# A change to a kernel

A Trainium2 kernel in raw Bass. Each change is traced through the code before it is run; then its result is given, and at the end why.

## The reference

~~~python
import numpy as np
import jax
import jax.numpy as jnp
def _softmax(x, axis=-1):
    return jax.nn.softmax(x, axis=axis)
def _gelu(x):
    return jax.nn.gelu(x, approximate=True)
def _silu(x):
    return jax.nn.silu(x)
def _sigmoid(x):
    return jax.nn.sigmoid(x)
def _layernorm(x, axis=-1, eps=1e-05):
    m = jnp.mean(x, axis=axis, keepdims=True)
    v = jnp.var(x, axis=axis, keepdims=True)
    return (x - m) / jnp.sqrt(v + eps)
def _scatter_add(tgt, idx, src, axis=0):
    return tgt.at[idx].add(src)
def _segment_sum(src, seg, n):
    return jax.ops.segment_sum(src, seg, n)
kernel_name = 'mk_gnn_preln_d2_gnn_r16_e65abf'
def setup_inputs(seed: int=0):
    np.random.seed(seed)
    _w = jnp.asarray
    def _rec_inputs():
        import jax
        import jax.numpy as jnp
        _gk = jax.random.key(seed)
        x = -0.000202 + 1 * jax.random.normal(jax.random.fold_in(_gk, 1), (3125, 128), jnp.float32)
        _s = jax.random.randint(jax.random.fold_in(_gk, 2), (50000,), 0, 3125, jnp.int32)
        _d = jax.random.randint(jax.random.fold_in(_gk, 3), (50000,), 0, 3125, jnp.int32)
        _loop = jnp.arange(3125, dtype=jnp.int32)
        src = jnp.concatenate([_s, _d, _loop])
        dst = jnp.concatenate([_d, _s, _loop])
        _o = jnp.argsort(dst, stable=True)
        src = src[_o]
        dst = dst[_o]
        edge_type_4 = jax.random.randint(jax.random.fold_in(_gk, 14), (103125,), 0, 4, jnp.int32)
        return (x, src, dst, edge_type_4)
    x, src, dst, edge_type_4 = _rec_inputs()
    def _L0_gnn_setup():
        import jax, jax.numpy as jnp
        import numpy as np
        N_NODES = 3125
        N_EDGES = 37500
        IN_DIM = 128
        HOP_NUM = 10
        ALPHA = 0.1
        key = jax.random.key(seed)
        k_h, k_d, k_r, k_src, k_dst = jax.random.split(key, 5)
        h = jax.random.normal(k_h, (N_NODES, IN_DIM), dtype=jnp.float32)
        d = jax.random.uniform(k_d, (N_NODES,), dtype=jnp.float32)
        layer_reg = jax.random.uniform(k_r, (HOP_NUM,), dtype=jnp.float32)
        src = jax.random.randint(k_src, (N_EDGES,), 0, N_NODES, dtype=jnp.int64)
        dst = jax.random.randint(k_dst, (N_EDGES,), 0, N_NODES, dtype=jnp.int64)
        return {'h': h, 'd': d, 'layer_reg': layer_reg, 'src': src, 'dst': dst}
    _L0_gnn_all = _L0_gnn_setup()
    _L0_gnn_in = {k: v for k, v in _L0_gnn_all.items() if k in ('layer_reg',)}
    del _L0_gnn_all
    def _L1_gnn_setup():
        import jax, jax.numpy as jnp
        import numpy as np
        N_NODES = 3125
        N_EDGES = 37500
        DIM = 128
        N_EDGE_TYPES = 4
        N_STEPS = 4
        def _gru_cell(x, h, w_ih, w_hh, b_ih, b_hh):
            gi = x @ w_ih.T + b_ih
            gh = h @ w_hh.T + b_hh
            i_r, i_z, i_n = jnp.split(gi, 3, axis=-1)
            h_r, h_z, h_n = jnp.split(gh, 3, axis=-1)
            r = jax.nn.sigmoid(i_r + h_r)
            z = jax.nn.sigmoid(i_z + h_z)
            n = jnp.tanh(i_n + r * h_n)
            return (1.0 - z) * n + z * h
        def _step(embedding, src, dst, etype, W_msg, b_msg, w_ih, w_hh, b_ih, b_hh):
            n = embedding.shape[0]
            m = (embedding @ W_msg.T + b_msg).reshape(n, N_EDGE_TYPES, DIM)
            q = m[src, etype]
            r = jax.ops.segment_sum(q, dst, num_segments=n)
            return _gru_cell(r, embedding, w_ih, w_hh, b_ih, b_hh)
        key = jax.random.key(seed)
        ks = jax.random.split(key, 9)
        bound = 1.0 / np.sqrt(DIM)
        return {'embedding': jax.random.normal(ks[0], (N_NODES, DIM), dtype=jnp.float32), 'edge_uv': jax.random.randint(ks[1], (2, N_EDGES), 0, N_NODES, dtype=jnp.int64), 'edge_type': jax.random.randint(ks[2], (N_EDGES,), 0, N_EDGE_TYPES, dtype=jnp.int64), 'W_msg': jax.random.uniform(ks[3], (DIM * N_EDGE_TYPES, DIM), jnp.float32, -bound, bound), 'b_msg': jax.random.uniform(ks[4], (DIM * N_EDGE_TYPES,), jnp.float32, -bound, bound), 'w_ih': jax.random.uniform(ks[5], (3 * DIM, DIM), jnp.float32, -bound, bound), 'w_hh': jax.random.uniform(ks[6], (3 * DIM, DIM), jnp.float32, -bound, bound), 'b_ih': jax.random.uniform(ks[7], (3 * DIM,), jnp.float32, -bound, bound), 'b_hh': jax.random.uniform(ks[8], (3 * DIM,), jnp.float32, -bound, bound)}
    _L1_gnn_all = _L1_gnn_setup()
    _L1_gnn_in = {k: v for k, v in _L1_gnn_all.items() if k in ('W_msg', 'b_msg', 'w_ih', 'w_hh', 'b_ih', 'b_hh')}
    del _L1_gnn_all
    return {'x': x, 'src': src, 'dst': dst, 'edge_type_4': edge_type_4, 'L0_gnn_layer_reg': _L0_gnn_in['layer_reg'], 'L1_gnn_W_msg': _L1_gnn_in['W_msg'], 'L1_gnn_b_msg': _L1_gnn_in['b_msg'], 'L1_gnn_w_ih': _L1_gnn_in['w_ih'], 'L1_gnn_w_hh': _L1_gnn_in['w_hh'], 'L1_gnn_b_ih': _L1_gnn_in['b_ih'], 'L1_gnn_b_hh': _L1_gnn_in['b_hh']}
def reference(x, src, dst, edge_type_4, L0_gnn_layer_reg, L1_gnn_W_msg, L1_gnn_b_msg, L1_gnn_w_ih, L1_gnn_w_hh, L1_gnn_b_ih, L1_gnn_b_hh):
    import jax
    import jax.numpy as jnp
    def _L0_gnn_ref(h, d, layer_reg, src, dst):
        import jax, jax.numpy as jnp
        import numpy as np
        N_NODES = 3125
        N_EDGES = 37500
        IN_DIM = 128
        HOP_NUM = 10
        ALPHA = 0.1
        e = d[dst] * d[src]
        feat = h
        for i in range(HOP_NUM):
            msg = feat[src] * e[:, None]
            agg = jax.ops.segment_sum(msg, dst, num_segments=N_NODES)
            feat_p = agg * (1.0 - ALPHA) + ALPHA * h
            r = layer_reg[i]
            feat = feat_p * r + (1.0 - r) * feat
        return feat
    def _L1_gnn_ref(embedding, edge_uv, edge_type, W_msg, b_msg, w_ih, w_hh, b_ih, b_hh):
        import jax, jax.numpy as jnp
        import numpy as np
        N_NODES = 3125
        N_EDGES = 37500
        DIM = 128
        N_EDGE_TYPES = 4
        N_STEPS = 4
        def _gru_cell(x, h, w_ih, w_hh, b_ih, b_hh):
            gi = x @ w_ih.T + b_ih
            gh = h @ w_hh.T + b_hh
            i_r, i_z, i_n = jnp.split(gi, 3, axis=-1)
            h_r, h_z, h_n = jnp.split(gh, 3, axis=-1)
            r = jax.nn.sigmoid(i_r + h_r)
            z = jax.nn.sigmoid(i_z + h_z)
            n = jnp.tanh(i_n + r * h_n)
            return (1.0 - z) * n + z * h
        def _step(embedding, src, dst, etype, W_msg, b_msg, w_ih, w_hh, b_ih, b_hh):
            n = embedding.shape[0]
            m = (embedding @ W_msg.T + b_msg).reshape(n, N_EDGE_TYPES, DIM)
            q = m[src, etype]
            r = jax.ops.segment_sum(q, dst, num_segments=n)
            return _gru_cell(r, embedding, w_ih, w_hh, b_ih, b_hh)
        src, dst = (edge_uv[0], edge_uv[1])
        for _ in range(N_STEPS):
            embedding = _step(embedding, src, dst, edge_type, W_msg, b_msg, w_ih, w_hh, b_ih, b_hh)
        return embedding
    edge_index = jnp.stack([src, dst])
    deg = jnp.maximum(jax.ops.segment_sum(jnp.ones(dst.shape, jnp.float32), dst, num_segments=3125), 1.0)
    deg_isqrt = deg ** (-0.5)
    h = jnp.maximum(_layernorm(x, axis=-1), 0.0)
    x = x + _L0_gnn_ref(h, deg_isqrt, L0_gnn_layer_reg, src, dst)
    h = jnp.maximum(_layernorm(x, axis=-1), 0.0)
    x = x + _L1_gnn_ref(h, edge_index, edge_type_4, L1_gnn_W_msg, L1_gnn_b_msg, L1_gnn_w_ih, L1_gnn_w_hh, L1_gnn_b_ih, L1_gnn_b_hh)
    return x
_drawn_inputs = setup_inputs
def setup_inputs(seed=0):
    import zlib
    import numpy as np
    out = dict(_drawn_inputs(seed))
    spreads = {}
    factors = {}
    for name, (base, spread) in spreads.items():
        noise = np.random.default_rng([zlib.crc32(name.encode()), seed]).standard_normal(out[name].shape)
        drawn = base * np.exp(spread * noise) if base else spread * noise
        out[name] = jnp.asarray(drawn.astype(out[name].dtype))
    for name, factor in factors.items():
        out[name] = (out[name] * factor).astype(out[name].dtype)
    return out
~~~

## The kernel

This version passes the check below. Parts that the changes do not touch are left out, as marked.

~~~python
from contextlib import ExitStack
import concourse.bass as bass
from concourse import mybir
DT = mybir.dt
F32, F16, F8, I32, U8 = DT.float32, DT.float16, DT.float8e4, DT.int32, DT.uint8
ALU = mybir.AluOpType
ACT = mybir.ActivationFunctionType
AX = mybir.AxisListType
ds = bass.ds
N = 3125
E = 103125
F = 128
TILES = 25
Q = N // TILES
CH = 125
NCH = E // CH
ROWS = 75
PER = NCH // ROWS
W = 8
QB = Q + 1
PAD = NCH + W + 7
CA = TILES * TILES
TYPES = 4
HOPS = 10
STEPS = 4
ALPHA = 0.1
EPS = 1e-5
ONE = 1024
UNIT = 512.0
BOUND = 11.4
EMB = 2048.0
LEAST = 2.0 ** -20
MAGIC = 12582912.0
SIZES = [4, 4, 4, 4, 3, 3, 3]
START = [sum(SIZES[:k]) for k in range(7)]
BLOCKS = len(SIZES)
BLOCK_OF = [k for k, n in enumerate(SIZES) for _ in range(n)]
AHEAD = 4
LAG = 21
RING = 5
PS0 = 12
DIGITS = 5
LOADS = (TYPES + 1) * DIGITS
BIG = CA * 128
TILE_BYTES = TILES * 128
LO, MANY, LOWBITS = 0, QB, 0x03030303
LANES, LANE = 3, 9
KP = 228
KQ = 1024
BQ = 8
NB = 16
BLOCK_BYTES = CA * BQ
BASE_EXPONENT = 117
TWOS, NIBBLES = 0x33333333, 0x0f0f0f0f
BANKS = 8
class Chain:
    def __init__(self, eng, sem):
        self.eng, self.sem, self.base, self.k = eng, sem, 0, 0
    def __call__(self, ins):
        self.k += 1
        ins.then_inc(self.sem, 1)
        self.eng.wait_ge(self.sem, self.base + self.k)
    def loop(self, i, per):
        self.start, self.per = self.base + self.k, per
        self.base, self.k = self.start + i * per, 0
    def done(self, count):
        assert self.k == self.per, (self.k, self.per)
        self.base, self.k = self.start + count * self.per, 0
def build(nc, x, src, dst, edge_type, layer_reg, w_msg, b_msg, w_ih, w_hh, b_ih, b_hh, out):
    scr_mm = nc.dram_tensor("chunk_minmax", (2, NCH), F32).ap()
    scr_win = nc.dram_tensor("windows", (2, QB), I32).ap()
    packed_dram = nc.dram_tensor("packed_counts", (128, NB, BLOCK_BYTES), U8).ap()
    x2_dram = nc.dram_tensor("x_after_hops", (Q, TILES * F), F32).ap()
    digits_dram = nc.dram_tensor("digit_counts", (LOADS, 128, BIG), U8).ap()
    ctx = ExitStack()
    with ctx:
        def sb(name, shape, dt, where=None):
            return (where or ctx).enter_context(nc.sbuf_tensor(name, shape, dt))
        def sem(name):
            return ctx.enter_context(nc.semaphore(name))
        big1 = sb("big1", [128, BIG], U8)
# ... lines 82 to 128 left out
        windows = sb("windows_row", [1, 2 * QB], I32)
# ... lines 130 to 135 left out
        with ExitStack() as b:
            keys = sb("keys", [128, PAD], F32, b)
            tab = sb("tab", [128, 2, PAD], F16, b)
            win = sb("win", [128, 2, 2, W], F32, b)
            win_p = sb("win_p", [128, 2, W], F16, b)
            win_x = sb("win_x", [128, 3], F32, b)
            hot_pair = sb("hot_pair", [128, 2, W, KP], F16, b)
            hot_pair_x = sb("hot_pair_x", [128, KP], F16, b)
            hot_place = sb("hot_place", [128, 2, 128, W], F16, b)
            hot_place_x = sb("hot_place_x", [128, 128], F16, b)
            iota_pair = sb("iota_pair", [128, KP], F16, b)
            iota_place = sb("iota_place", [128, 128, W], F16, b)
            q_off = sb("q_off", [128, QB], F32, b)
            stat_x = sb("stat_x", [128, TILES, 6], F32, b)
# ... lines 150 to 164 left out
        with ExitStack() as b:
            words = sb("words", [128, 2, KP, BQ], I32, b)
            packed = sb("packed", [128, 2, BLOCK_BYTES], U8, b)
            dig = sb("dig", [128, 3, BLOCK_BYTES // 4], I32, b)
        with ExitStack() as b:
            edge_i = sb("edge_i", [128, 3, PER * CH], I32, b)
            edge_p = sb("edge_p", [128, 3, PER * CH], F32, b)
# ... lines 172 to 201 left out
            tab_f = sb("tab_f", [128, PAD], F32, b)
# ... lines 203 to 207 left out
        ps = ctx.enter_context(nc.psum_tensor("ps", [128, 8, 512], F32))
# ... lines 209 to 217 left out
        s_bnd, s_bndr = sem("message_bound_made"), sem("message_bound_shared")
        s_sq, s_sqr = sem("variance_made"), sem("root_made")
        s_prep = sem("staging_free")
        s_wst, s_hot, s_hot_used = sem("window_staged"), sem("onehots_made"), sem("onehots_used")
        s_xs_g = sem("extra_weighed")
        s_xs, s_more, s_more_used = sem("extra_staged"), sem("extra_made"), sem("extra_used")
        s_taken, s_bytes, s_digits = sem("counts_taken"), sem("lanes_parted"), sem("digits_summed")
        s_iota_g = sem("general_iota_made")
# ... lines 226 to 229 left out
        s_packed = [sem("packed_stored_even"), sem("packed_stored_odd")]
# ... lines 231 to 293 left out
        def _(pool):
            pool.memset(ident[:, :], 0.0).then_inc(s_const, 1)
            pool.wait_ge(s_const, 1)
            pool.affine_select(out=ident[:, :], in_=ident[:, :], compare_op=ALU.not_equal, fill=1.0, base=0,
                               pattern=[[-1, 128]], channel_multiplier=1).then_inc(s_const, 1)
            pool.iota(chunk[:, :], [[1, NCH]], base=0, channel_multiplier=0,
                      allow_small_or_imprecise_dtypes=True).then_inc(s_const, 1)
            pool.iota(q25[:, :], [[TILES - 1, 2]], base=0, channel_multiplier=TILES,
                      allow_small_or_imprecise_dtypes=True).then_inc(s_const, 1)
            pool.iota(iota_pair[:, :], [[1, KP]], base=0, channel_multiplier=0,
                      allow_small_or_imprecise_dtypes=True).then_inc(s_const, 1)
            pool.iota(iota_place[:, :, :], [[1, 128], [0, W]], base=0, channel_multiplier=0,
                      allow_small_or_imprecise_dtypes=True).then_inc(s_const, 1)
            pool.iota(q_off[:, :], [[KQ, QB]], base=0, channel_multiplier=0,
                      allow_small_or_imprecise_dtypes=True).then_inc(s_const, 1)
            pool.memset(ones16[:, :], 1.0).then_inc(s_const, 1)
            pool.memset(onesf[:, :], 1.0).then_inc(s_const, 1)
# ... lines 311 to 314 left out
            def stage(n, q, b, hot, staged):
                lo = pool.value_load(windows[0:1, ds(q, 1)], min_val=0, max_val=NCH)
                pool.wait_ge(hot, W * n + W)
                pool.tensor_tensor(win[0:CH, b, 0, :], keys[0:CH, ds(lo, W)], q_off[0:CH, ds(q, 1)].broadcast_to([CH, W]), ALU.subtract)
                pool.tensor_copy(win[0:CH, b, 1, :], tab[0:CH, 1, ds(lo, W)])
                pool.tensor_copy(win_p[0:CH, b, :], tab[0:CH, 0, ds(lo, W)]).then_inc(staged, 1)
            with pool.Fori(0, Q // 2) as i:
                stage(2 * i, 2 * i, 0, s_hot, s_wst)
                stage(2 * i + 1, 2 * i + 1, 1, s_hot, s_wst)
            stage(Q - 1, Q - 1, 0, s_hot, s_wst)
            def share_largest():
                pool.wait_ge(s_dm, 1)
                pool.partition_all_reduce(w_all, w_max[:, :], 128, bass.bass_isa.ReduceOp.max).then_inc(s_dmr, 1)
# ... lines 328 to 331 left out
            with pool.If(over_any > 0):
                pool.wait_ge(s_tables, 1)
                pool.iota(iota_pair_g[:, :], [[1, CA + 1]], base=0, channel_multiplier=0,
                          allow_small_or_imprecise_dtypes=True).then_inc(s_iota_g, 1)
                with pool.Fori(0, LOADS) as load:
                    with pool.Fori(0, QB // 2) as i:
                        for b in range(2):
                            stage(QB * load + 2 * i + b, 2 * i + b, b, s_hot_g, s_wst_g)
# ... lines 340 to 358 left out
        def _(act):
# ... lines 360 to 368 left out
            def root(n):
                act.wait_ge(s_sq, n)
                act.activation(rs[0:Q, 1, :], rs[0:Q, 0, :], ACT.Sqrt).then_inc(s_sqr, 1)
# ... lines 372 to 390 left out
            def summed(q, register, more_used):
                act.reg_add(register, register, act.value_load(windows[0:1, ds(q + MANY, 1)], min_val=0, max_val=NCH))
                act.wait_ge(more_used, act.snap(register))
            def evacuate(blk, b, j):
                q = BQ * blk + j
                act.wait_ge(s_hot_used, W * q + 3 * W)
                summed(q, extras, s_more_used)
                act.activation(words[:, b, :, j], ps[:, j, 0:KP], ACT.Copy, scale=float(ONE)).then_inc(s_taken, 1)
            def part_lanes(blk, turn, b, last):
                act.wait_ge(s_taken, last + 1 + BANKS)
                act.wait_ge(s_digits, blk + 1)
                act.wait_ge(s_packed[b], 16 * turn + 16)
                lanes = words[:, b, :, :].bitcast(U8).rearrange("p n (q l) -> p (n q) l", l=4)
                for l in range(LANES):
                    n = min(LANE, TILES - l * LANE) * TILES * BQ
                    at = l * LANE * TILES * BQ
                    ins = act.activation(packed[:, b, at:at + n], lanes[:, 0:n, l], ACT.Copy)
                ins.then_inc(s_bytes, 1)
            def block_of(turn, b, n):
                blk = 2 * turn + b
                act.wait_ge(s_bytes, blk + 1)
                for j in range(n):
                    evacuate(blk, b, j)
                part_lanes(blk, turn, b, BQ * blk + n - 1)
            with act.Fori(0, NB // 2 - 1) as i:
                block_of(i, 0, BQ)
                block_of(i, 1, BQ)
            block_of(NB // 2 - 1, 0, BQ)
            block_of(NB // 2 - 1, 1, Q - (NB - 1) * BQ)
            root(1)
            act.wait_ge(s_mean, 1)
            for c in range(TILES):
# ... lines 423 to 447 left out
            def high(s, first, last):
                for a in range(first, last):
                    act.wait_ge(s_mfull, TILES * s + a + 2)
                    act.activation(m_parts[0:Q, a, 0, :], m_full[0:Q, a % 2, :], ACT.Copy).then_inc(s_hi, 1)
            def emb_high(first, n):
                act.activation(emb_parts[:, 0, ds(first, n), :], emb[:, ds(first, n), :], ACT.Copy, scale=EMB).then_inc(s_eh, 1)
# ... lines 454 to 471 left out
                def next_step():
                    with act.If(s < STEPS - 1):
                        high(s + 1, 0, 2)
# ... lines 475 to 488 left out
        def _(pe):
            def wait_alone(sem, value):
                pe.wait_ge(sem, value)
                pe.ldweights(ones16[:, :], tile_position=(0, 0))
# ... lines 493 to 511 left out
            pe.reg_mov(extras, 0)
            extras_g = pe.alloc_register("general_extras_seen")
            pe.reg_mov(extras_g, 0)
            pe.sem_inc(s_hot_used, 2 * W)
            pe.sem_inc(s_hot_used_g, W)
            def count(q, b, j):
                pe.wait_ge(s_taken, q + 1)
                for w in range(W):
                    pe.wait_ge(s_hot, W * q + w + 2 * W + 1)
                    pe.matmul(ps[:, j, 0:KP], hot_place[0:CH, b, :, w], hot_pair[0:CH, b, w, :],
                              start=w == 0, stop=w == W - 1, skip_group_check=True).then_inc(s_hot_used, 1)
                many = pe.value_load(windows[0:1, ds(q + MANY, 1)], min_val=0, max_val=NCH)
                with pe.If(many > 0):
                    with pe.Fori(0, many):
                        pe.reg_add(extras, extras, 1)
                        pe.wait_ge(s_more, pe.snap(extras))
                        pe.matmul(ps[:, j, 0:KP], hot_place_x[0:CH, :], hot_pair_x[0:CH, :],
                                  start=False, stop=False, skip_group_check=True).then_inc(s_more_used, 1)
            def count_general(n, q, b):
# ... lines 531 to 541 left out
                with pe.If(many > 0):
                    with pe.Fori(0, many):
# ... lines 544 to 547 left out
                        pe.matmul(second, hot_place_x[0:CH, :], hot_pair_g[0:CH, W, 512 - PS0:CA],
                                  start=False, stop=False, skip_group_check=True).then_inc(s_more_used_g, 1)
            with pe.Fori(0, NB - 1) as i:
                for j in range(BQ):
                    count(BQ * i + j, j % 2, j)
            for j in range(Q - (NB - 1) * BQ):
                count(BQ * (NB - 1) + j, j % 2, j)
            pe.wait_ge(s_digits, NB + 2)
            for c in range(TILES):
                for a in range(TILES):
# ... lines 558 to 581 left out
            def both(parts, a):
                return parts[0:Q, a, :, :].rearrange("p h f -> p (h f)")
# ... lines 584 to 617 left out
            def message(s, a):
                pe.wait_ge(s_mfull, TILES * s + max(a, 1))
                for n, (h, w) in enumerate(((0, 0), (0, 1), (1, 0))):
                    last = pe.matmul(ps[0:Q, 6 + a % 2, :], emb_parts[:, h, a, :], w_parts[:, w, :], start=n == 0, stop=n == 2)
                last.then_inc(s_m, 1)
# ... lines 623 to 626 left out
                def product(out, j, value, start, stop):
                    for m, (h, w) in enumerate(((0, 0), (0, 1), (1, 0))):
                        last = pe.matmul(out, g_parts[:, w, j * F:(j + 1) * F], value(h), start=start and m == 0, stop=stop and m == 2)
                    return last
                def r(h):
                    return r_parts[:, bank, h, 0:n]
# ... lines 633 to 661 left out
                def message_when_ready(s, a):
                    pe.wait_ge(s_el, BLOCKS * s + BLOCK_OF[a] + 1)
                    message(s, a)
# ... lines 665 to 676 left out
                    def block_gates(k):
                        gates(BLOCKS * s + k, SIZES[k] * Q, k % 2, lambda h: emb_parts[:, h, START[k]:START[k] + SIZES[k], :])
# ... lines 679 to 713 left out
        def _(dve):
            steps, steps_g = Chain(dve, s_dve), Chain(dve, s_dve_g)
            def step(ins):
                steps(ins)
            TS, STT, TT = dve.tensor_scalar, dve.scalar_tensor_tensor, dve.tensor_tensor
            def rsqrt(value, plus, to, n):
                root_of(value, plus)
                one_over_root(to, n)
            def root_of(value, plus):
                TS(rs[0:Q, 0, :], value, plus, None, ALU.add).then_inc(s_sq, 1)
# ... lines 724 to 730 left out
            def magnitude(ap, of, by):
                step(TS(ap, of, by, None, ALU.mult))
                step(STT(out=ap, in0=ap, scalar=-1.0, in1=ap, op0=ALU.mult, op1=ALU.max))
            dve.memset(keys[:, :], -1e6)
            step(dve.memset(tab[:, :, :], 0.0))
            target, source, kind = (edge_i[0:ROWS, j, :] for j in range(3))
            key, place, weight = (edge_p[0:ROWS, j, :] for j in range(3))
# ... lines 738 to 793 left out
            dve.wait_ge(s_wtr, 1)
            dve.sem_inc(s_prep, 1)
            dve.sem_inc(s_digits, 2)
            dve.sem_inc(s_hot, 2 * W)
            dve.sem_inc(s_hot_g, 2 * W)
            dve.sem_inc(s_digit_g, 2)
            dve.wait_ge(s_win_in, 16)
# ... lines 801 to 811 left out
            def onehots(q, b):
                many = dve.value_load(windows[0:1, ds(q + MANY, 1)], min_val=0, max_val=NCH)
                dve.wait_ge(s_wst, q + 1)
                dve.wait_ge(s_hot_used, W * q + W)
                TT(hot_place[0:CH, b, :, :], iota_place[0:CH, :, :],
                   win_p[0:CH, b:b + 1, :].broadcast_to([CH, 128, W]), ALU.is_equal)
                for w in range(W):
                    TS(hot_pair[0:CH, b, w, :], iota_pair[0:CH, :], win[0:CH, b, 0, w:w + 1],
                       win[0:CH, b, 1, w:w + 1], ALU.is_equal, ALU.mult).then_inc(s_hot, 1)
                with dve.If(many > 0):
                    lo = dve.value_load(windows[0:1, ds(q, 1)], min_val=0, max_val=NCH - 1)
                    with dve.Fori(0, many) as j:
                        dve.reg_add(made, made, 1)
                        dve.wait_ge(s_more_used, dve.snap(made))
                        col = nc.s_assert_within(lo + j + W, 0, PAD - 1)
                        TS(win_x[0:CH, 0:1], keys[0:CH, ds(col, 1)], q_off[0:CH, ds(q, 1)], None, ALU.subtract)
                        dve.tensor_copy(win_x[0:CH, 1:3], tab[0:CH, :, ds(col, 1)].rearrange("p j o -> p (j o)"))\
                           .then_inc(s_xs, 1)
                        dve.wait_ge(s_xs, dve.snap(made))
                        TS(hot_place_x[0:CH, :], iota_place[0:CH, :, 0], win_x[0:CH, 1:2], None, ALU.is_equal)
                        TS(hot_pair_x[0:CH, :], iota_pair[0:CH, :], win_x[0:CH, 0:1], win_x[0:CH, 2:3],
                           ALU.is_equal, ALU.mult).then_inc(s_more, 1)
            def sum_digits(blk, b):
                dve.wait_ge(s_bytes, blk + 3)
                x, low, high, lower = packed[:, b, :].bitcast(I32), dig[:, 0, :], dig[:, 1, :], dig[:, 2, :]
                u16 = [d.bitcast(DT.uint16) for d in (low, high, lower)]
                TS(low, x, TWOS, None, ALU.bitwise_and)
                step(TS(high, x, 2, TWOS, ALU.logical_shift_right, ALU.bitwise_and))
                step(TT(u16[0], u16[0], u16[1], ALU.add))
                TS(high, low, NIBBLES, None, ALU.bitwise_and)
                step(TS(lower, low, 4, NIBBLES, ALU.logical_shift_right, ALU.bitwise_and))
                step(TT(big1[:, :].bitcast(DT.uint16).rearrange("p (n q) -> p n q", q=64)[:, :, ds(4 * blk, 4)],
                        u16[1].rearrange("p (n q) -> p n q", q=4), u16[2].rearrange("p (n q) -> p n q", q=4), ALU.add))
                dve.sem_inc(s_digits, 1)
            def onehots_general(n, q, b, m):
                many = dve.value_load(windows[0:1, ds(q + MANY, 1)], min_val=0, max_val=NCH)
                dve.wait_ge(s_wst_g, n + 1)
                weights = win[0:CH, b, 1, :]
                steps_g(TS(weights, weights, want[0:CH, ds(m, 1)], every[0:CH, ds(m, 1)], ALU.is_equal, ALU.max))
                dve.wait_ge(s_hot_used_g, W * n + 1)
                TT(hot_place[0:CH, b, :, :], iota_place[0:CH, :, :],
                   win_p[0:CH, b:b + 1, :].broadcast_to([CH, 128, W]), ALU.is_equal)
                for w in range(W):
                    dve.wait_ge(s_hot_used_g, W * n + w + 1)
                    TS(hot_pair_g[0:CH, w, :], iota_pair_g[0:CH, :], win[0:CH, b, 0, w:w + 1],
                       win[0:CH, b, 1, w:w + 1], ALU.is_equal, ALU.mult).then_inc(s_hot_g, 1)
                with dve.If(many > 0):
                    lo = dve.value_load(windows[0:1, ds(q, 1)], min_val=0, max_val=NCH - 1)
                    with dve.Fori(0, many) as j:
                        dve.reg_add(made_g, made_g, 1)
                        dve.wait_ge(s_more_used_g, dve.snap(made_g))
                        col = nc.s_assert_within(lo + j + W, 0, PAD - 1)
                        TS(win_x[0:CH, 0:1], keys[0:CH, ds(col, 1)], q_off[0:CH, ds(q, 1)], None, ALU.subtract)
                        dve.tensor_copy(win_x[0:CH, 1:3], tab[0:CH, :, ds(col, 1)].rearrange("p j o -> p (j o)"))\
                           .then_inc(s_xs_n, 1)
                        dve.wait_ge(s_xs_n, dve.snap(made_g))
                        TS(win_x[0:CH, 2:3], win_x[0:CH, 2:3], want[0:CH, ds(m, 1)], every[0:CH, ds(m, 1)],
                           ALU.is_equal, ALU.max).then_inc(s_xs_g, 1)
                        dve.wait_ge(s_xs_g, dve.snap(made_g))
                        TS(hot_place_x[0:CH, :], iota_place[0:CH, :, 0], win_x[0:CH, 1:2], None, ALU.is_equal)
                        TS(hot_pair_g[0:CH, W, :], iota_pair_g[0:CH, :], win_x[0:CH, 0:1], win_x[0:CH, 2:3],
                           ALU.is_equal, ALU.mult).then_inc(s_more_g, 1)
            HEAD = BQ // 2
            for j in range(HEAD):
                onehots(j, j % 2)
            with dve.Fori(0, NB // 2 - 1) as i:
                steps.loop(i, 8)
                for b in range(2):
                    for j in range(BQ):
                        onehots(2 * BQ * i + BQ * b + HEAD + j, j % 2)
                    sum_digits(2 * i + b, b)
            steps.done(NB // 2 - 1)
            for j in range(BQ):
                onehots(BQ * (NB - 2) + HEAD + j, j % 2)
            sum_digits(NB - 2, 0)
            for q in range(BQ * (NB - 1) + HEAD, Q):
                onehots(q, q % 2)
            dve.wait_ge(s_wout, 1)
            dve.wait_ge(s_x, 16)
            for c in range(TILES):
# ... lines 892 to 900 left out
            def wait_carrier():
                dve.memset(scrap[:, :], 0)
# ... lines 903 to 932 left out
            with dve.If(over_any > 0):
# ... lines 934 to 937 left out
                step_g(TS(tab_e[width, 0, :], tab_f[width, :].bitcast(I32), 23, None, ALU.logical_shift_right))
                step_g(TS(tab_e[width, 0, :], tab_e[width, 0, :], -float(BASE_EXPONENT), 0.0, ALU.add, ALU.max))
                step_g(TS(tab_e[width, 1, :], tab_e[width, 0, :], 3, None, ALU.logical_shift_right))
                step_g(STT(out=keys[width, :], in0=tab_e[width, 1, :], scalar=float(LANE * TILES), in1=keys[width, :],
                           op0=ALU.mult, op1=ALU.add))
                step_g(TS(tab_e[width, 0, :], tab_e[width, 0, :], 7, None, ALU.bitwise_and))
                step_g(TS(tab_e[width, 0, :], tab_e[width, 0, :], 127.0, None, ALU.add))
# ... lines 945 to 950 left out
                    last = dve.memset(mask[:, d:d + 1], 15 << 4 * d)
                steps_g(last)
                dve.sem_inc(s_tables, 1)
                dve.wait_ge(s_iota_g, 1)
                dve.sem_inc(s_epi, 1)
                dve.sem_inc(s_epi_m, 1)
                def digit(n, q, b, d):
                    dve.wait_ge(s_taken_g, n + 3)
                    steps_g(TS(cnt_m[:, :], cnt_i[:, b, :], mask[:, ds(d, 1)], None, ALU.bitwise_and))
                    wait_carrier()
                    steps_g(TS(cnt_8[:, :], cnt_m[:, :], 1.0 / UNIT, None, ALU.mult, saturate=False))
                    steps_g(dve.tensor_copy(big1[:, :].rearrange("p (n q) -> p n q", q=128)[:, :, ds(q, 1)]
                                            .rearrange("p n q -> p (n q)"), cnt_8[:, :].bitcast(U8)))
                    dve.sem_inc(s_digit_g, 1)
# ... lines 965 to 993 left out
            def split(step, value, c, parts, power, rest=None):
                at = parts[0:Q, c, :, :] if isinstance(c, int) else parts[0:Q, ds(c, 1), :, :].rearrange("p c h f -> p (c h) f")
                step(TS(at[:, 0, :], value, power, None, ALU.mult))
                if rest:
                    rest()
                return STT(out=at[:, 1, :], in0=value, scalar=power, in1=at[:, 0, :], op0=ALU.mult, op1=ALU.subtract)
            def tile_of(m, c):
                return m[0:Q, c, :] if isinstance(c, int) else m[0:Q, ds(c, 1), :].rearrange("p c f -> p (c f)")
            def column(m, c):
                return m[0:Q, c:c + 1] if isinstance(c, int) else m[0:Q, ds(c, 1)]
            def carry(step, value, c, h):
                step(TS(hop_tmp[0:Q, 2, :], value, keep[0:Q, ds(h, 1)], None, ALU.mult))
                step(STT(out=tile_of(g, c), in0=tile_of(hd, c), scalar=anchor[0:Q, ds(h, 1)], in1=hop_tmp[0:Q, 2, :],
                         op0=ALU.mult, op1=ALU.add))
            def new_features(step, bank, c):
                step(STT(out=hop_tmp[0:Q, 0, :], in0=bank[:, 0:F], scalar=column(coef, c),
                         in1=tile_of(g, c), op0=ALU.mult, op1=ALU.add))
                step(STT(out=hop_tmp[0:Q, 1, :], in0=bank[:, F:2 * F], scalar=column(coef, c),
                         in1=hop_tmp[0:Q, 0, :], op0=ALU.mult, op1=ALU.add))
            def hop_tile(step, bank, c, h, parts, read):
                new = hop_tmp[0:Q, 1, :]
                new_features(step, bank, c)
                read()
                return split(step, new, c, parts, scale[0:Q, ds(h + 1, 1)].bitcast(F32),
                             lambda: carry(step, new, c, h + 1))
            def update_scales(step):
                def f(m, k):
                    return m[:, k:k + 1].bitcast(F32)
# ... lines 1022 to 1054 left out
            def finish_tile(step, value, c):
                step(STT(out=x2[0:Q, c, :], in0=value, scalar=sqd[0:Q, c:c + 1], in1=x_again[0:Q, c, :],
                         op0=ALU.mult, op1=ALU.add))
                step(dve.bn_stats(stat6[0:Q, c % 2, :], x2[0:Q, c, :]))
                step(dve.bn_aggr(stats[0:Q, c, :], stat6[0:Q, c % 2, :]))
# ... lines 1060 to 1104 left out
                def hop(h, par, before):
                    step(TS(coef[0:Q, :], inv_deg[0:Q, :], gain[0:Q, ds(h, 1)], None, ALU.mult))
                    for c in range(TILES):
                        dve.wait_ge(s_acc, before + c + 1)
                        hop_tile(step, ps[0:Q, (par * TILES + c) % RING, :], c, h, (parts1, parts0)[par],
                                 lambda: dve.sem_inc(s_ring, 1)).then_inc(s_parts, 1)
# ... lines 1111 to 1135 left out
            def low(s, a):
                dve.wait_ge(s_hi, TILES * s + a + 1)
                TT(m_parts[0:Q, a, 1, :], m_full[0:Q, a % 2, :], m_parts[0:Q, a, 0, :], ALU.subtract).then_inc(s_mp, 1)
            def bias(s, a):
                dve.wait_ge(s_mp, TILES * s + max(a, 1))
                dve.wait_ge(s_m, TILES * s + a + 1)
                STT(out=m_full[0:Q, a % 2, :], in0=ps[0:Q, 6 + a % 2, :], scalar=1.0 / EMB, in1=bias_msg[0:Q, :],
                    op0=ALU.mult, op1=ALU.add).then_inc(s_mfull, 1)
            def messages(s, first, last):
                for a in range(first, last):
                    bias(s, a)
                    if a > first:
                        low(s, a - 1)
                low(s, last - 1)
            def low_sums(turn, n, bank):
                dve.wait_ge(s_rt, turn + 1)
                STT(out=r_parts[:, bank, 1, 0:n], in0=ps[:, bank, 0:n], scalar=r_out, in1=r_parts[:, bank, 0, 0:n],
                    op0=ALU.mult, op1=ALU.subtract).then_inc(s_rl, 1)
# ... lines 1154 to 1166 left out
            def emb_low(first, n):
                STT(out=emb_parts[:, 1, ds(first, n), :], in0=emb[:, ds(first, n), :], scalar=EMB,
                    in1=emb_parts[:, 0, ds(first, n), :], op0=ALU.mult, op1=ALU.subtract).then_inc(s_el, 1)
# ... lines 1170 to 1192 left out
                    def next_bias():
                        with dve.If(s < STEPS - 1):
                            for a in range(2, AHEAD):
                                bias(s + 1, a)
# ... lines 1197 to 1233 left out
_INS = ["x", "src", "dst", "edge_type_4", "L0_gnn_layer_reg", "L1_gnn_W_msg", "L1_gnn_b_msg",
        "L1_gnn_w_ih", "L1_gnn_w_hh", "L1_gnn_b_ih", "L1_gnn_b_hh"]
def kernel(**inputs):
# ... lines 1237 to 1242 left out
    for name in _INS:
        a = _np.ascontiguousarray(inputs[name])
        arrays[f"in_{name}"] = a
        args.append(nc.dram_tensor(f"in_{name}", a.shape, _mybir.dt.from_np(a.dtype), kind="ExternalInput").ap())
    out = nc.dram_tensor("out_0", (N, F), F32, kind="ExternalOutput").ap()
# ... lines 1248 to 1251 left out
~~~

## The check

Each version is built for the chip and then run in the instruction-level simulator with its race detector on. The run must end, and the outputs must be finite and agree with the reference within bounds. A version can fail by a data race, a semaphore race, a deadlock, NaN or inf, wrong values, a read of memory that it has not written, or a refusal by the build. The simulator fills memory that was never written with NaN and refuses most reads of bytes that still belong to an earlier tile.

## Change 1, to the kernel above

~~~diff
--- before.py
+++ after.py
@@ -53,6 +53,7 @@
 BASE_EXPONENT = 117
 TWOS, NIBBLES = 0x33333333, 0x0f0f0f0f
 BANKS = 8
+DEPTH = 4
 class Chain:
     def __init__(self, eng, sem):
         self.eng, self.sem, self.base, self.k = eng, sem, 0, 0
@@ -137,13 +138,14 @@
             keys = sb("keys", [128, PAD], F32, b)
             tab = sb("tab", [128, 2, PAD], F16, b)
             win = sb("win", [128, 2, 2, W], F32, b)
+            win_key = sb("win_key", [128, DEPTH, W], F16, b)
+            win_pw = sb("win_pw", [128, DEPTH, 2, W], F16, b)
             win_p = sb("win_p", [128, 2, W], F16, b)
             win_x = sb("win_x", [128, 3], F32, b)
-            hot_pair = sb("hot_pair", [128, 2, W, KP], F16, b)
             hot_pair_x = sb("hot_pair_x", [128, KP], F16, b)
             hot_place = sb("hot_place", [128, 2, 128, W], F16, b)
             hot_place_x = sb("hot_place_x", [128, 128], F16, b)
-            iota_pair = sb("iota_pair", [128, KP], F16, b)
+            iota_pair = sb("iota_pair", [128, KP, W], F16, b)
             iota_place = sb("iota_place", [128, 128, W], F16, b)
             q_off = sb("q_off", [128, QB], F32, b)
             stat_x = sb("stat_x", [128, TILES, 6], F32, b)
@@ -165,7 +167,10 @@
         with ExitStack() as b:
             words = sb("words", [128, 2, KP, BQ], I32, b)
             packed = sb("packed", [128, 2, BLOCK_BYTES], U8, b)
-            dig = sb("dig", [128, 3, BLOCK_BYTES // 4], I32, b)
+            dig = sb("dig", [128, 2, BLOCK_BYTES // 4], I32, b)
+            hot_pair = sb("hot_pair", [128, DEPTH, KP, W], F16, b)
+            marks = sb("marks", [128, DEPTH, 128, W], F16, b)
+            weighed = sb("weighed", [128, DEPTH, 128, W], F16, b)
         with ExitStack() as b:
             edge_i = sb("edge_i", [128, 3, PER * CH], I32, b)
             edge_p = sb("edge_p", [128, 3, PER * CH], F32, b)
@@ -218,7 +223,8 @@
         s_bnd, s_bndr = sem("message_bound_made"), sem("message_bound_shared")
         s_sq, s_sqr = sem("variance_made"), sem("root_made")
         s_prep = sem("staging_free")
-        s_wst, s_hot, s_hot_used = sem("window_staged"), sem("onehots_made"), sem("onehots_used")
+        s_wst, s_pairs, s_hot_used = sem("window_staged"), sem("pair_onehots_made"), sem("onehots_used")
+        s_marks, s_weighed = sem("place_onehots_made"), sem("place_onehots_weighed")
         s_xs_g = sem("extra_weighed")
         s_xs, s_more, s_more_used = sem("extra_staged"), sem("extra_made"), sem("extra_used")
         s_taken, s_bytes, s_digits = sem("counts_taken"), sem("lanes_parted"), sem("digits_summed")
@@ -300,7 +306,7 @@
                       allow_small_or_imprecise_dtypes=True).then_inc(s_const, 1)
             pool.iota(q25[:, :], [[TILES - 1, 2]], base=0, channel_multiplier=TILES,
                       allow_small_or_imprecise_dtypes=True).then_inc(s_const, 1)
-            pool.iota(iota_pair[:, :], [[1, KP]], base=0, channel_multiplier=0,
+            pool.iota(iota_pair[:, :, :], [[1, KP], [0, W]], base=0, channel_multiplier=0,
                       allow_small_or_imprecise_dtypes=True).then_inc(s_const, 1)
             pool.iota(iota_place[:, :, :], [[1, 128], [0, W]], base=0, channel_multiplier=0,
                       allow_small_or_imprecise_dtypes=True).then_inc(s_const, 1)
@@ -318,10 +324,26 @@
                 pool.tensor_tensor(win[0:CH, b, 0, :], keys[0:CH, ds(lo, W)], q_off[0:CH, ds(q, 1)].broadcast_to([CH, W]), ALU.subtract)
                 pool.tensor_copy(win[0:CH, b, 1, :], tab[0:CH, 1, ds(lo, W)])
                 pool.tensor_copy(win_p[0:CH, b, :], tab[0:CH, 0, ds(lo, W)]).then_inc(staged, 1)
-            with pool.Fori(0, Q // 2) as i:
-                stage(2 * i, 2 * i, 0, s_hot, s_wst)
-                stage(2 * i + 1, 2 * i + 1, 1, s_hot, s_wst)
-            stage(Q - 1, Q - 1, 0, s_hot, s_wst)
+            def stage_window(q, b):
+                lo = pool.value_load(windows[0:1, ds(q, 1)], min_val=0, max_val=NCH)
+                pool.wait_ge(s_hot_used, q + 1)
+                pool.tensor_copy(win_pw[0:CH, b, :, :], tab[0:CH, :, ds(lo, W)])
+                pool.tensor_tensor(win_key[0:CH, b, :], keys[0:CH, ds(lo, W)], q_off[0:CH, ds(q, 1)].broadcast_to([CH, W]),
+                                   ALU.subtract).then_inc(s_wst, 1)
+            def weigh(q, b):
+                pool.wait_ge(s_marks, q + 1)
+                pool.tensor_tensor(weighed[0:CH, b, :, :], marks[0:CH, b, :, :],
+                                   win_pw[0:CH, b, 1:2, :].broadcast_to([CH, 128, W]), ALU.mult).then_inc(s_weighed, 1)
+            stage_window(0, 0)
+            stage_window(1, 1)
+            with pool.Fori(0, (Q - 3) // DEPTH) as i:
+                for j in range(DEPTH):
+                    stage_window(DEPTH * i + j + 2, (j + 2) % DEPTH)
+                    weigh(DEPTH * i + j, j)
+            for q in range((Q - 3) // DEPTH * DEPTH, Q):
+                if q + 2 < Q:
+                    stage_window(q + 2, (q + 2) % DEPTH)
+                weigh(q, q % DEPTH)
             def share_largest():
                 pool.wait_ge(s_dm, 1)
                 pool.partition_all_reduce(w_all, w_max[:, :], 128, bass.bass_isa.ReduceOp.max).then_inc(s_dmr, 1)
@@ -393,30 +415,42 @@
                 act.wait_ge(more_used, act.snap(register))
             def evacuate(blk, b, j):
                 q = BQ * blk + j
-                act.wait_ge(s_hot_used, W * q + 3 * W)
+                act.wait_ge(s_hot_used, q + 1 + DEPTH)
                 summed(q, extras, s_more_used)
+                if j == 0:
+                    act.wait_ge(s_bytes, blk + 1)
                 act.activation(words[:, b, :, j], ps[:, j, 0:KP], ACT.Copy, scale=float(ONE)).then_inc(s_taken, 1)
-            def part_lanes(blk, turn, b, last):
-                act.wait_ge(s_taken, last + 1 + BANKS)
-                act.wait_ge(s_digits, blk + 1)
-                act.wait_ge(s_packed[b], 16 * turn + 16)
+            def part_lane(turn, b, l, last):
+                blk = 2 * turn + b
+                if l == 0:
+                    act.wait_ge(s_taken, last + 1 + BANKS)
+                    act.wait_ge(s_digits, blk + 1)
+                    act.wait_ge(s_packed[b], 16 * turn + 16)
                 lanes = words[:, b, :, :].bitcast(U8).rearrange("p n (q l) -> p (n q) l", l=4)
-                for l in range(LANES):
-                    n = min(LANE, TILES - l * LANE) * TILES * BQ
-                    at = l * LANE * TILES * BQ
-                    ins = act.activation(packed[:, b, at:at + n], lanes[:, 0:n, l], ACT.Copy)
-                ins.then_inc(s_bytes, 1)
-            def block_of(turn, b, n):
+                n = min(LANE, TILES - l * LANE) * TILES * BQ
+                at = l * LANE * TILES * BQ
+                ins = act.activation(packed[:, b, at:at + n], lanes[:, 0:n, l], ACT.Copy)
+                if l == LANES - 1:
+                    ins.then_inc(s_bytes, 1)
+            def block_of(turn, b, n, turn_before):
                 blk = 2 * turn + b
-                act.wait_ge(s_bytes, blk + 1)
                 for j in range(n):
-                    evacuate(blk, b, j)
-                part_lanes(blk, turn, b, BQ * blk + n - 1)
+                    if j >= 2:
+                        evacuate(blk, b, j - 2)
+                    elif turn_before is not None:
+                        evacuate(2 * turn_before + 1 - b, 1 - b, BQ - 2 + j)
+                    if 3 <= j < 3 + LANES and turn_before is not None:
+                        part_lane(turn_before, 1 - b, j - 3, 16 * turn_before + BQ * (1 - b) + BQ - 1)
+            block_of(0, 0, BQ, None)
             with act.Fori(0, NB // 2 - 1) as i:
-                block_of(i, 0, BQ)
-                block_of(i, 1, BQ)
-            block_of(NB // 2 - 1, 0, BQ)
-            block_of(NB // 2 - 1, 1, Q - (NB - 1) * BQ)
+                block_of(i, 1, BQ, i)
+                block_of(i + 1, 0, BQ, i)
+            block_of(NB // 2 - 1, 1, Q - (NB - 1) * BQ, NB // 2 - 1)
+            evacuate(NB - 1, 1, 3)
+            part_lane(NB // 2 - 1, 0, 2, BQ * (NB - 1) - 1)
+            evacuate(NB - 1, 1, 4)
+            for l in range(LANES):
+                part_lane(NB // 2 - 1, 1, l, Q - 1)
             root(1)
             act.wait_ge(s_mean, 1)
             for c in range(TILES):
@@ -512,14 +546,16 @@
             pe.reg_mov(extras, 0)
             extras_g = pe.alloc_register("general_extras_seen")
             pe.reg_mov(extras_g, 0)
-            pe.sem_inc(s_hot_used, 2 * W)
+            pe.sem_inc(s_hot_used, DEPTH)
             pe.sem_inc(s_hot_used_g, W)
             def count(q, b, j):
                 pe.wait_ge(s_taken, q + 1)
+                pe.wait_ge(s_pairs, q + 1)
+                pe.wait_ge(s_weighed, q + 1)
                 for w in range(W):
-                    pe.wait_ge(s_hot, W * q + w + 2 * W + 1)
-                    pe.matmul(ps[:, j, 0:KP], hot_place[0:CH, b, :, w], hot_pair[0:CH, b, w, :],
-                              start=w == 0, stop=w == W - 1, skip_group_check=True).then_inc(s_hot_used, 1)
+                    last = pe.matmul(ps[:, j, 0:KP], weighed[0:CH, b, :, w], hot_pair[0:CH, b, :, w],
+                                     start=w == 0, stop=w == W - 1, skip_group_check=True)
+                last.then_inc(s_hot_used, 1)
                 many = pe.value_load(windows[0:1, ds(q + MANY, 1)], min_val=0, max_val=NCH)
                 with pe.If(many > 0):
                     with pe.Fori(0, many):
@@ -549,9 +585,9 @@
                                   start=False, stop=False, skip_group_check=True).then_inc(s_more_used_g, 1)
             with pe.Fori(0, NB - 1) as i:
                 for j in range(BQ):
-                    count(BQ * i + j, j % 2, j)
+                    count(BQ * i + j, j % DEPTH, j)
             for j in range(Q - (NB - 1) * BQ):
-                count(BQ * (NB - 1) + j, j % 2, j)
+                count(BQ * (NB - 1) + j, j % DEPTH, j)
             pe.wait_ge(s_digits, NB + 2)
             for c in range(TILES):
                 for a in range(TILES):
@@ -794,7 +830,6 @@
             dve.wait_ge(s_wtr, 1)
             dve.sem_inc(s_prep, 1)
             dve.sem_inc(s_digits, 2)
-            dve.sem_inc(s_hot, 2 * W)
             dve.sem_inc(s_hot_g, 2 * W)
             dve.sem_inc(s_digit_g, 2)
             dve.wait_ge(s_win_in, 16)
@@ -812,12 +847,11 @@
             def onehots(q, b):
                 many = dve.value_load(windows[0:1, ds(q + MANY, 1)], min_val=0, max_val=NCH)
                 dve.wait_ge(s_wst, q + 1)
-                dve.wait_ge(s_hot_used, W * q + W)
-                TT(hot_place[0:CH, b, :, :], iota_place[0:CH, :, :],
-                   win_p[0:CH, b:b + 1, :].broadcast_to([CH, 128, W]), ALU.is_equal)
-                for w in range(W):
-                    TS(hot_pair[0:CH, b, w, :], iota_pair[0:CH, :], win[0:CH, b, 0, w:w + 1],
-                       win[0:CH, b, 1, w:w + 1], ALU.is_equal, ALU.mult).then_inc(s_hot, 1)
+                dve.wait_ge(s_hot_used, q + 1)
+                TT(marks[0:CH, b, :, :], iota_place[0:CH, :, :],
+                   win_pw[0:CH, b, 0:1, :].broadcast_to([CH, 128, W]), ALU.is_equal).then_inc(s_marks, 1)
+                TT(hot_pair[0:CH, b, :, :], iota_pair[0:CH, :, :],
+                   win_key[0:CH, b:b + 1, :].broadcast_to([CH, KP, W]), ALU.is_equal).then_inc(s_pairs, 1)
                 with dve.If(many > 0):
                     lo = dve.value_load(windows[0:1, ds(q, 1)], min_val=0, max_val=NCH - 1)
                     with dve.Fori(0, many) as j:
@@ -829,19 +863,18 @@
                            .then_inc(s_xs, 1)
                         dve.wait_ge(s_xs, dve.snap(made))
                         TS(hot_place_x[0:CH, :], iota_place[0:CH, :, 0], win_x[0:CH, 1:2], None, ALU.is_equal)
-                        TS(hot_pair_x[0:CH, :], iota_pair[0:CH, :], win_x[0:CH, 0:1], win_x[0:CH, 2:3],
+                        TS(hot_pair_x[0:CH, :], iota_pair[0:CH, :, 0], win_x[0:CH, 0:1], win_x[0:CH, 2:3],
                            ALU.is_equal, ALU.mult).then_inc(s_more, 1)
             def sum_digits(blk, b):
                 dve.wait_ge(s_bytes, blk + 3)
-                x, low, high, lower = packed[:, b, :].bitcast(I32), dig[:, 0, :], dig[:, 1, :], dig[:, 2, :]
-                u16 = [d.bitcast(DT.uint16) for d in (low, high, lower)]
+                x, low, high = packed[:, b, :].bitcast(I32), dig[:, 0, :], dig[:, 1, :]
+                low16, high16 = low.bitcast(DT.uint16), high.bitcast(DT.uint16)
                 TS(low, x, TWOS, None, ALU.bitwise_and)
                 step(TS(high, x, 2, TWOS, ALU.logical_shift_right, ALU.bitwise_and))
-                step(TT(u16[0], u16[0], u16[1], ALU.add))
-                TS(high, low, NIBBLES, None, ALU.bitwise_and)
-                step(TS(lower, low, 4, NIBBLES, ALU.logical_shift_right, ALU.bitwise_and))
-                step(TT(big1[:, :].bitcast(DT.uint16).rearrange("p (n q) -> p n q", q=64)[:, :, ds(4 * blk, 4)],
-                        u16[1].rearrange("p (n q) -> p n q", q=4), u16[2].rearrange("p (n q) -> p n q", q=4), ALU.add))
+                step(TT(low16, low16, high16, ALU.add))
+                step(TS(high16, low16, 1.0 + 1.0 / 16, None, ALU.mult))
+                step(TS(big1[:, :].bitcast(I32).rearrange("p (n q) -> p n q", q=32)[:, :, ds(2 * blk, 2)],
+                        high.rearrange("p (n q) -> p n q", q=2), NIBBLES, None, ALU.bitwise_and))
                 dve.sem_inc(s_digits, 1)
             def onehots_general(n, q, b, m):
                 many = dve.value_load(windows[0:1, ds(q + MANY, 1)], min_val=0, max_val=NCH)
@@ -871,21 +904,19 @@
                         TS(hot_place_x[0:CH, :], iota_place[0:CH, :, 0], win_x[0:CH, 1:2], None, ALU.is_equal)
                         TS(hot_pair_g[0:CH, W, :], iota_pair_g[0:CH, :], win_x[0:CH, 0:1], win_x[0:CH, 2:3],
                            ALU.is_equal, ALU.mult).then_inc(s_more_g, 1)
-            HEAD = BQ // 2
-            for j in range(HEAD):
-                onehots(j, j % 2)
+            for j in range(BQ):
+                onehots(j, j % DEPTH)
             with dve.Fori(0, NB // 2 - 1) as i:
                 steps.loop(i, 8)
                 for b in range(2):
                     for j in range(BQ):
-                        onehots(2 * BQ * i + BQ * b + HEAD + j, j % 2)
-                    sum_digits(2 * i + b, b)
+                        onehots(2 * BQ * i + BQ * (b + 1) + j, j % DEPTH)
+                        if j == BQ - 2:
+                            sum_digits(2 * i + b, b)
             steps.done(NB // 2 - 1)
-            for j in range(BQ):
-                onehots(BQ * (NB - 2) + HEAD + j, j % 2)
+            for q in range(BQ * (NB - 1), Q):
+                onehots(q, q % DEPTH)
             sum_digits(NB - 2, 0)
-            for q in range(BQ * (NB - 1) + HEAD, Q):
-                onehots(q, q % 2)
             dve.wait_ge(s_wout, 1)
             dve.wait_ge(s_x, 16)
             for c in range(TILES):
~~~

### Trace

1. The diff, hunk by hunk.
- `DEPTH = 4` is added.
- Block one gains `win_key` (F16) and `win_pw` (F16) and loses `hot_pair`. `iota_pair` becomes `[128, KP, W]`.
- The `words` block: `dig` shrinks to two planes; `hot_pair`, `marks` and `weighed` arrive, four slots each.
- `s_hot` goes; `s_pairs`, `s_marks` and `s_weighed` appear.
- Pool: the `iota_pair` pattern changes; `stage_window` and `weigh` replace the three `stage` calls.
- ACT: `evacuate` waits on new values; `part_lane` runs inside the next block.
- PE: `s_hot_used` starts at 4 and counts once per `q`; `count` reads `weighed`.
- DVE: the pre-increment of `s_hot` is removed; `onehots`, `sum_digits` and the order of the calls change.

2. Space. Block one: `hot_pair` frees 7296 bytes, `iota_pair` adds 3192, the windows add 64 and 128, so it shrinks by 3912. The `words` block: `dig` frees 5000, `hot_pair` adds 14592, `marks` and `weighed` 8192 each, so +25976 per partition. Its printed tensors come to 14592 + 10000 + 10000 + 30976 = 65568. The other blocks are partly left out, so no total can be formed.

3. Pool slots. Stages 0 and 1 come first. The loop has (125−3)//4 = 30 trips: trip 0 stages 2..5 in slots 2, 3, 0, 1 and weighs 0..3; trip 29 stages 118..121 and weighs 116..119. The tail stages 122..124 and weighs 120..124. Every slot equals `q % 4`.

4. Is a slot reused early? `stage_window(q)` waits `s_hot_used >= q + 1`; with 4 pre-counted, matmul `q-4` is complete. That matmul waited on `s_pairs` and `s_weighed` at `q-3`, so the DVE reads of `win_pw` and `win_key` and the Pool reads of `marks` and `win_pw` are over. `onehots(q)` waits the same value before writing `marks` and `hot_pair`. `weigh(q)` follows `s_marks`, hence the same wait. One increment on the eighth matmul suffices: the Trainium skill's TensorE page says that matmuls complete in program order.

5. Can Pool read `win_pw` before its copy lands? `weigh(q)` waits for marks made after `s_wst`. The increment sits on the second Pool instruction, and each Q7 core works in FIFO order on its own partitions. Closed.

6. PE and ACT. `evacuate` waits `q + 5`, which is matmul `q`. PE's `s_taken >= q + 1`, with eight pre-counted banks implied by `last + 1 + BANKS`, means that `q-8` was evacuated. Evacuation order is 0..5 in block 0, then 6, 7, 8.. in block 1, always ascending, so `summed` stays cumulative. Loop trips i=0..6 cover blocks 1 to 14. Block 15 has five entries: evacuations 118, 119, 120, 121, 122, then 123, lane 2 of block 14, 124, then block 15's lanes.

7. `words` reuse. At `j == 0` ACT waits `s_bytes >= blk + 1`. `sum_digits` waiting `blk + 3` implies two pre-counts, so this means block `blk-2` was parted, which is the same slot. Block `blk-1` is parted in the other slot. Closed.

8. Deadlock? `sum_digits(0)` runs after `onehots(14)` and needs block 0 parted, whose lane 2 follows evacuation 11; DVE has already made 14. At the end `sum_digits(14)` needs evacuation 123, after `onehots(124)`. `part_lane(blk)` needs `sum_digits(blk-2)`, issued after `onehots(8*blk - 2)`. No cycle. The call for block 15 is in left-out lines.

9. Arithmetic of `sum_digits`. Nibbles reach 3+3 = 6. Multiplying a uint16 by 17/16 gives nibble sums of at most 12, so no carry, and a fraction of at most 6/16, so rounding and truncation agree. 26214·17/16 is exact in fp32. The mask keeps the sums n0+n1 and n2+n3. The `big1` view is 625×32 words, and block 15 takes words 30..31. Four `step` calls, twice, match `steps.loop(i, 8)`.

10. The removed `dve.sem_inc(s_hot, 2 * W)`: the old first `stage` waited on it after DVE had made `keys` and `tab`. The new wait is met by PE's own `pe.sem_inc(s_hot_used, DEPTH)`. Is the read of `keys` still ordered? Pool must have some wait before `value_load(windows...)`; those lines are left out, and whether the windows row follows all table writes is not printed. A race is possible but not shown.

11. Values in `win_key`. It is F16, whereas `win[..., 0, :]` was F32. Inside the tile the key is 0..224, exact in fp16; neighbours at ±1024 cannot round into that range. What of padding? `dve.memset(keys[:, :], -1e6)` fills columns to 840, while data fill `NCH` = 825. For `q = 124` about 825 edges remain, 6.6 chunks, so `lo` is about 818 and the window is 818..825. Column 825 is padding: -1e6 − 126976 = -1126976, far past fp16's 65504. The Pool subtract therefore produces -inf unless the conversion saturates, on which the Trainium skill is silent. It happens for any last-tile count from 751 to 875.

12. What follows from -inf? `is_equal` against the iota gives 0, and `tab` weight there is 0, so the counts stay right and the output finite. The fault is an infinity on the way, met only if non-finite intermediates are refused.

13. Weighing. Slots, counts and arithmetic close. Ranked first is the fp16 overflow in `win_key` on the last window, which does not depend on the schedule; next is the possible unordered first read of `keys`. The forecast is an infinity on the way, with a pass the near alternative, should the conversion saturate or the infinity be tolerated.

Verdict before the run: it produces NaN or inf (chance of passing: 42 in 100).

### Result

The version produced NaN or inf.

~~~text
NonfiniteError: win_key has 28500 nonfinite elements, 12.5%
~~~

## Trying a fix

Step 11 found it: `win_key` overflows fp16 on padding. The 28500 nonfinite elements are 125 × 228, one of W = 8 columns (12.5%) in the broadcast read by `onehots`. A repair needs padding finite after every `q_off` and outside both pair iotas; one `keys` fill supplies that.

~~~diff
--- before.py
+++ after.py
@@ -768,5 +768,5 @@
                 step(TS(ap, of, by, None, ALU.mult))
                 step(STT(out=ap, in0=ap, scalar=-1.0, in1=ap, op0=ALU.mult, op1=ALU.max))
-            dve.memset(keys[:, :], -1e6)
+            dve.memset(keys[:, :], float(62 * KQ + 800))
             step(dve.memset(tab[:, :, :], 0.0))
             target, source, kind = (edge_i[0:ROWS, j, :] for j in range(3))
~~~

The fill is 64288. Subtracting 0 to 126976 leaves 64288 down to -62688, inside fp16; near zero the values are 800 and -224, so neither the 228-entry iota nor the general 0..625 one matches. No space or semaphore changes. The remaining risks are a left-out line that relies on a hugely negative pad, the first `keys` read of step 10, and later faults hidden by the stop at the last window. Chance of passing: 78 in 100.

The patched version passed the check.

The run confirms that with the fill at 64288 no non-finite value is met and the outputs agree; the patched version was not run on a chip. The patch cures the overflow and gives up nothing of the change. "after every `q_off`" is wider than needed: only windows that reach column 825 count. On the main path a match would add 0, as the weight is 0.

## Why change 1 failed

The rule comes from fp16's range: an operand narrowed to F16 has to hold every difference stored in it, padding included, and its largest finite value is 65504. Before the change, `win[0:CH, b, 0, :]` held the same difference in F32, so the large negative padding stayed finite.

On a chip the comparison with 0..227 would be false for -inf, NaN or a saturated value, and the padding weight is 0, so finite correct counts follow: by the code, likely only the checker objects (not run).

The trace in hindsight. Step 11 decided it, and its numbers hold. Its range "751 to 875" is exactly the range that gives `lo` = 818, seven chunks and one padding column.

The result settles the doubt about saturation: the simulator's conversion does not saturate, and non-finite intermediates are refused. Step 10's doubt, the first read of `keys`, rested on left-out lines; the patched version adds no wait for it and passed the race detector, so no such race was reported. Step 2 could form no total because other blocks are partly left out, and step 8 left block 15's `sum_digits` call to unseen lines; the patched version was built and ran to its end, so neither stopped it.

To carry over. When a staged operand is narrowed from F32 to F16, compute the extreme value that padding sentinels and the largest offset produce in it, not only the values inside the useful range.
